# A change to a kernel

A Trainium2 kernel in raw Bass. Each change is traced through the code before it is run; then its result is given, and at the end why.

## The inputs

From the reference program:

~~~python
kernel_name = 'mk_hybrid_d1_jaxref_r8_d302f4'
~~~

The reference program's inputs, by name, type and shape:

~~~text
L0_attn_a_hidden_states: float32 [4, 256, 256]
L0_attn_a_in_proj_w: float32 [1344, 256]
L0_attn_a_conv_w: float32 [768, 4]
L0_attn_a_conv_b: float32 [768]
L0_attn_a_dt_bias: float32 [64]
L0_attn_a_A_log: float32 [64]
L0_attn_a_D: float32 [64]
L0_attn_a_norm_w: float32 [512]
L0_attn_a_out_proj_w: float32 [256, 512]
L0_attn_b_wq: float32 [256, 256]
L0_attn_b_wk: float32 [64, 256]
L0_attn_b_wv: float32 [64, 256]
L0_attn_b_wo: float32 [256, 256]
L0_ffn_router_w: float32 [8, 256]
L0_ffn_gate_up_proj: float32 [8, 256, 1024]
L0_ffn_down_proj: float32 [8, 512, 256]
L0_ffn_shared_gate_w: float32 [256, 512]
L0_ffn_shared_up_w: float32 [256, 512]
L0_ffn_shared_down_w: float32 [512, 256]
~~~

## The kernel

This version passes the check below. Parts that the changes do not touch are left out, as marked.

~~~python
from contextlib import ExitStack
import concourse.bass as bass
from concourse import mybir
from concourse.alu_op_type import AluOpType as ALU
F32 = mybir.dt.float32
BF16 = mybir.dt.bfloat16
I32 = mybir.dt.int32
U32 = mybir.dt.uint32
ACT = mybir.ActivationFunctionType
AX = mybir.AxisListType
P = 128
B, L, D = 4, 256, 256
TOK = B * L
NT = TOK // P
KD = D // P
EPS = 1e-5
E, FI = 8, 512
# ... lines 18 to 24 left out
    def step(self):
        self.n += 1
        return 1
def ffn_stage(nc, x, W, tag, load_behind=None):
    with ExitStack() as ctx:
# ... lines 30 to 33 left out
        def sem(name):
            return ctx.enter_context(nc.semaphore(tag + name))
        C = W["consts"]
        stats = sb("stats", [P, NT, 6])
        meanvar = sb("meanvar", [P, NT, 2])
        rstd = sb("rstd", [P, NT])
        vareps = sb("vareps", [P, NT])
        xn = sb("xn", [P, NT, D])
        xscaled = sb("xscaled", [P, NT, D])
        xnT = sb("xnT", [P, KD, TOK])
        logitT = sb("logitT", [E, TOK])
        logit = sb("logit", [P, NT, E])
        top = sb("top", [P, NT])
# ... lines 47 to 50 left out
        before = sb("before", [P, NT + 1, E])
# ... lines 52 to 72 left out
        dve_done = sem("dve_done")
        var_ready = sem("var_ready")
        rstd_ready = sem("rstd_ready")
        xn_ready = sem("xn_ready")
# ... lines 77 to 81 left out
        top_ready = sem("top_ready")
# ... lines 83 to 113 left out
        def _(sp):
# ... lines 115 to 130 left out
        def _(pool):
            pool.wait_ge(var_ready, 1)
            pool.tensor_tensor(rstd[:, :], vareps[:, :], C["minus_half"], ALU.pow).then_inc(rstd_ready, 1)
# ... lines 134 to 143 left out
        def _(dve):
# ... lines 145 to 166 left out
            dve.tensor_tensor(t3, onehot[:, :, :], C["weigh"], ALU.mult).then_inc(dve_done, own.step())
# ... lines 168 to 185 left out
            dve.tensor_tensor(t3, tiles_of[:, :].unsqueeze(1).broadcast_to([P, E, E]), C["upto"], ALU.mult).then_inc(dve_done, own.step())
            dve.wait_ge(dve_done, own.n)
            dve.tensor_reduce(tile_end[:, :], t3, AX.X, ALU.add).then_inc(dve_done, own.step())
            dve.wait_ge(dve_done, own.n)
            dve.tensor_tensor(base[:, :], tile_end[:, :], tiles_of[:, :], ALU.subtract).then_inc(dve_done, own.step())
            dve.tensor_tensor(rank[:, :, :], rank[:, :, :], before[:, 0:NT, :], ALU.add).then_inc(dve_done, own.step())
            dve.tensor_tensor(cmp[:, :, :], tile_end[0:1, :].unsqueeze(1).broadcast_to([1, NR, E]), C["tile_no"], ALU.is_le).then_inc(dve_done, own.step())
            dve.wait_ge(dve_done, own.n)
            dve.scalar_tensor_tensor(t3, base[:, :].unsqueeze(1).broadcast_to([P, NT, E]), float(P), rank[:, :, :], ALU.mult, ALU.add).then_inc(dve_done, own.step())
            dve.tensor_reduce(expf[:, :], cmp[:, :, :], AX.X, ALU.add).then_inc(dve_done, own.step())
            dve.wait_ge(dve_done, own.n)
            dve.tensor_tensor(rank[:, :, :], t3, onehot[:, :, :], ALU.mult).then_inc(dve_done, own.step())
            dve.tensor_scalar(expert[:, :], expf[:, :], float(E - 1), None, ALU.min).then_inc(dve_done, own.step())
            dve.wait_ge(dve_done, own.n)
            dve.tensor_reduce(slotf[:, :], rank[:, :, :], AX.X, ALU.add).then_inc(dve_done, own.step())
# ... lines 201 to 203 left out
            for t in range(NT):
                dve.tensor_scalar(xscaled[:, t, :], xn[:, t, :], score[:, t:t + 1], None, ALU.mult).then_inc(route_ready, 1)
            def step(j, u, jn):
                if NT <= jn + 1 < NJ:
                    r1 = j + 1 - NT
                    dve.wait_ge(xgT_in_psum, r1 + 1)
                    dve.wait_ge(gu_ready, j)
                    dve.tensor_copy(xgT[(u + 1) % 2][:, :, :], px[:, 0:D].rearrange("p (k n) -> p k n", k=KD)).then_inc(xgT_ready, 1)
                if jn < NJ:
                    dve.wait_ge(silu_ready, j + 1)
                    if jn >= 2:
                        dve.wait_ge(hT_in_psum, j - 1)
                    dve.tensor_tensor(h[u][:, :], sg[u][:, :], gu[u][:, FI:], ALU.mult).then_inc(h_ready, 1)
                if jn >= 2:
                    dve.wait_ge(y_in_psum, j - 1)
                    if jn - 2 < NT:
                        dve.tensor_tensor(x[:, jn - 2, :], x[:, jn - 2, :], pd[u][:, 0:D], ALU.add).then_inc(y_taken, 1)
                    else:
                        if jn - 2 >= NT + 2:
                            dve.wait_ge(y_stored[u], 8 * (j - (2 + NT + u)))
                        dve.tensor_copy(yout[u][:, :], pd[u][:, 0:D]).then_inc(y_taken, 1)
# ... lines 225 to 229 left out
        def _(act):
            for g in range(NT // 2):
                act.wait_ge(xnT_in_psum, g + 1)
                act.activation(xnT[:, :, 2 * g * P:2 * (g + 1) * P], gu[0][:, (g % 2) * 512:(g % 2) * 512 + 512].rearrange("p (k n) -> p k n", k=KD),
                               ACT.Copy).then_inc(xnT_ready, 1)
            act.wait_ge(top_ready, 1)
            act.activation(score[:, :], top[:, :], ACT.Sigmoid).then_inc(score_ready, 1)
            def step(j, u, jn):
                if jn < NJ:
                    act.wait_ge(gu_ready, j + 1)
                    if jn >= 2:
                        act.wait_ge(h_ready, j - 1)
                    act.activation(sg[u][:, :], gu[u][:, 0:FI], ACT.Silu).then_inc(silu_ready, 1)
                if 1 <= jn <= NJ:
                    act.wait_ge(hT_in_psum, j)
                    if jn >= 3:
                        act.wait_ge(y_in_psum, j - 2)
                    act.activation(hT[(u + 1) % 2][:, :, :], pt[:, :].rearrange("p (k n) -> p k n", k=KF), ACT.Copy).then_inc(hT_ready, 1)
            steps(act, step)
        @block.tensor
        def _(pe):
            ident = C["ident"]
            for t in range(NT):
# ... lines 253 to 255 left out
                pe.wait_ge(xn_ready, t + 1)
# ... lines 257 to 260 left out
            for half in range(2):
                pe.wait_ge(xnT_ready, 2 * (half + 1))
                for k in range(KD):
                    mm = pe.matmul(gu[1][0:E, half * 512:(half + 1) * 512], W["router"][:, k, :], xnT[:, k, half * 512:(half + 1) * 512],
                                   start=(k == 0), stop=(k == KD - 1))
            mm.then_inc(logitT_in_psum, 1)
            pe.wait_ge(logitT_ready, 1)
            for t in range(NT):
                mm = pe.transpose(px[:, t * E:(t + 1) * E], logitT[:, t * P:(t + 1) * P], ident[0:E, 0:E])
            mm.then_inc(logit_in_psum, 1)
            def ranks():
                pe.wait_ge(onehot_ready, 1)
                oh = onehot[:, :, :].rearrange("p t e -> p (t e)")
                pe.matmul(pd[0][:, 0:NT * E], C["below"], oh, start=True, stop=True)
                pe.matmul(pd[0][:, NT * E:2 * NT * E], C["ones"], oh, start=True, stop=True).then_inc(ranks_in_psum, 1)
            def step(j, u, jn):
                if NT <= jn + 1 < NJ:
                    v = (u + 1) % 2
                    pe.wait_ge(xg_loaded[v], 8 * (j + (3 - NT - v)))
                    if jn >= NT:
                        pe.wait_ge(xgT_ready, j + 1 - NT)
                    for k in range(KD):
                        mm = pe.transpose(px[:, k * P:(k + 1) * P], xg[v][:, k * P:(k + 1) * P], ident)
                    mm.then_inc(xgT_in_psum, 1)
                if jn < NJ:
                    if jn < NT:
                        e = SHARED
                        pe.wait_ge(xnT_ready, jn // 2 + 1)
                    else:
                        pe.wait_ge(xgT_ready, j - NT + 1)
                        if jn == NT:
                            pe.wait_ge(W["late_loads"][1], 32)
                        e = pe.value_load(expert[0:1, bass.ds(j - NT, 1)], min_val=0, max_val=E - 1)
                    if jn >= 2:
                        pe.wait_ge(h_ready, j - 1)
                    for half in range(2):
                        for k in range(KD):
                            lhsT = xnT[:, k, jn * P:(jn + 1) * P] if jn < NT else xgT[u][:, k, :]
                            rhs = W["gate_up"][:, bass.ds(e, 1), k, half * FI:(half + 1) * FI]
                            mm = pe.matmul(gu[u][:, half * FI:(half + 1) * FI], lhsT, rhs.rearrange("p a n -> p (a n)"), start=(k == 0), stop=(k == KD - 1))
                    mm.then_inc(gu_ready, 1)
                if jn >= 2:
                    pe.wait_ge(hT_ready, j - 1)
                    if jn == 2:
                        pe.wait_ge(W["late_loads"][0], 16)
                    if jn >= 4:
                        pe.wait_ge(y_taken, j - 3)
                    e = SHARED if jn - 2 < NT else pe.value_load(expert[0:1, bass.ds(j - 2 - NT, 1)], min_val=0, max_val=E - 1)
                    for k in range(KF):
                        mm = pe.matmul(pd[u][:, 0:D], hT[u][:, k, :], W["down"][:, bass.ds(e, 1), k, :].rearrange("p a n -> p (a n)"),
                                       start=(k == 0), stop=(k == KF - 1))
                    mm.then_inc(y_in_psum, 1)
                if 1 <= jn <= NJ:
                    pe.wait_ge(h_ready, j)
                    for k in range(KF):
                        mm = pe.transpose(pt[:, k * P:(k + 1) * P], h[(u + 1) % 2][:, k * P:(k + 1) * P], ident)
                    mm.then_inc(hT_in_psum, 1)
                if jn == 0:
                    ranks()
            steps(pe, step)
H, HKV, HD = 32, 8, 8
G, HALF, REP = HKV // 2, 2, H // HKV
TS = L // P
ROWS = 64
TYPES = 6
QKV = (H + 2 * HKV) * HD
QK = (H + HKV) * HD
def attention_stage(nc, x, W, tag):
    with ExitStack() as ctx:
# ... lines 330 to 333 left out
        def sem(name):
            return ctx.enter_context(nc.semaphore(tag + name))
        C = W["consts"]
        stats = sb("stats", [P, TS, 6])
        meanvar = sb("meanvar", [P, TS, 2])
        rstd = sb("rstd", [P, TS])
        vareps = sb("vareps", [P, TS])
        xn = sb("xn", [P, TS, D])
        xnT = sb("xnT", [P, KD, L])
        ropeA = sb("ropeA", [P, QK])
        ropeB = sb("ropeB", [P, QK])
        parts = sb("parts", [P, 3, QK], BF16)
        qs = sb("qs", [P, TS, H, ROWS], BF16)
        ks = sb("ks", [P, TS, HKV, ROWS], BF16)
        qTa = sb("qTa", [P, G * REP, L], BF16)
        qTb = [sb(f"qTb{i}", [P, G, REP, L], BF16) for i in range(2)]
        kz = [sb(f"kz{i}", [P, G, HALF, L], BF16) for i in range(2)]
        V = [sb(f"V{i}", [P, TS, HKV, 32]) for i in range(2)]
        top = sb("top", [P, TS, H])
        rest = sb("rest", [P, H])
        probs = [sb(f"probs{i}", [P, 2 * 512]) for i in range(2)]
        oT = sb("oT", [P, REP, P])
        recip = sb("recip", [P, REP, 4])
        y = sb("y", [P, TS, HKV, REP, HD])
        yT = sb("yT", [P, KD, P])
        identb = sb("identb", [P, P], BF16)
        hide = sb("hide", [P, HALF, P], BF16)
        sT = [ps(f"sT{i}", [P, 2 * 512]) for i in range(2)]
        po = ps("po", [P, 512])
# ... lines 363 to 377 stand in the diff
        oT_in_psum = sem("oT_in_psum")
        oT_ready = sem("oT_ready")
        o_in_psum = sem("o_in_psum")
        y_ready = sem("y_ready")
        yT_in_psum = sem("yT_in_psum")
# ... lines 383 to 448 stand in the diff
                    sn = sinT.rearrange("p (h j) -> p h j", j=2)
                    rb = ropeB[:, :].rearrange("p (h j) -> p h j", j=2)
                    dve.tensor_tensor(ropeA[:, :], src[:, 0:QK], cosT, ALU.mult).then_inc(dve_done, own.step())
                    dve.tensor_tensor(rb[:, :, 0], qk[:, :, 1], sn[:, :, 0], ALU.mult).then_inc(dve_done, own.step())
                    dve.tensor_tensor(rb[:, :, 1], qk[:, :, 0], sn[:, :, 1], ALU.mult).then_inc(dve_done, own.step())
# ... lines 454 to 460 stand in the diff
                        dve.wait_ge(q1_copied, TS * b + t)
                    dve.tensor_copy(parts[:, 0, :], ropeA[:, :]).then_inc(dve_done, own.step())
                    dve.wait_ge(dve_done, own.n)
                    dve.tensor_tensor(ropeB[:, :], ropeA[:, :], parts[:, 0, :], ALU.subtract).then_inc(dve_done, own.step())
                    dve.wait_ge(dve_done, own.n)
                    dve.tensor_copy(parts[:, 1, :], ropeB[:, :]).then_inc(dve_done, own.step())
                    dve.wait_ge(dve_done, own.n)
                    dve.tensor_tensor(parts[:, 2, :], ropeB[:, :], parts[:, 1, :], ALU.subtract).then_inc(parts_ready, 1)
                    dve.wait_ge(parts_ready, TS * b + t + 1)
                    q2 = parts[:, 1, 0:H * HD].rearrange("p (h d) -> p h d", d=HD).unsqueeze(2).broadcast_to([P, H, 2, HD])
                    dve.tensor_copy(qs[:, t, :, 3 * HD:5 * HD].rearrange("p h (r d) -> p h r d", d=HD), q2).then_inc(dve_done, own.step())
                    dve.tensor_copy(qs[:, t, :, 5 * HD:6 * HD], parts[:, 2, 0:H * HD].rearrange("p (h d) -> p h d", d=HD)).then_inc(dve_done, own.step())
                    dve.memset(qs[:, t, :, TYPES * HD:TYPES * HD + 3], 0.0).then_inc(dve_done, own.step())
                    kp = parts[:, :, H * HD:QK].rearrange("p r (h d) -> p h r d", d=HD)
# ... lines 475 to 505 stand in the diff
                    t = q // 2
                    pot = ot[:, :].rearrange("p (i k r) -> p i k r", i=REP, k=4)
                    dve.wait_ge(o_in_psum, q + 1)
                    dve.reciprocal(recip[:, :, :], pot[:, :, :, HD]).then_inc(dve_done, own.step())
                    dve.wait_ge(dve_done, own.n)
                    for k in range(4):
                        ins = dve.tensor_tensor(y[:, t % TS, 4 * (q % 2) + k, :, :], pot[:, :, k, 0:HD],
                                                recip[:, :, k].unsqueeze(2).broadcast_to([P, REP, HD]), ALU.mult)
                        if k < 3:
                            ins.then_inc(dve_done, own.step())
                    ins.then_inc(y_ready, 1)
                if u % 8 == 2 and u >= 10:
                    t = u // 8 - 1
                    dve.wait_ge(yT_in_psum, t + 1)
                    dve.tensor_copy(yT[:, :, :], ot[:, 0:KD * P].rearrange("p (k n) -> p k n", k=KD)).then_inc(yT_ready, 1)
                if u % 8 == 3 and u >= 11:
# ... lines 522 to 576 stand in the diff
                        mm = pe.transpose(out[:, g * P:(g + 1) * P], ks[:, t, 2 * g:2 * g + 2, :].rearrange("p h r -> p (h r)"), identb[:, :])
                if kind in ("qTa", "qTb"):
                    if kind == "qTa":
# ... lines 580 to 607 stand in the diff
                    pe.matmul(sT[u % 2][:, sbk * 512:(sbk + 1) * 512], kz[b % 2][:, kv // 2, kv % 2, sbk * P:(sbk + 1) * P],
                                   qTb[b % 2][:, kv // 2, :, tt * P:(tt + 1) * P], start=True, stop=(sbk < tt))
                pe.matmul(sT[u % 2][:, tt * 512:(tt + 1) * 512], hide[:, 0, :], identb[:, :].unsqueeze(1).broadcast_to([P, REP, P]),
                          start=False, stop=True).then_inc(scores_ready, 1)
            def weigh(u):
                b, s = u // NU, u % NU
                tt, kv = UNITS[s]
                pe.wait_ge(probs_ready, u + 1)
                if u % 4 == 0 and u >= 4:
                    pe.wait_ge(oT_ready, u // 4)
                rows = po[32 * (kv % 4):32 * (kv % 4) + 32, :]
                for sbk in range(tt + 1):
                    mm = pe.matmul(rows, V[b % 2][:, sbk, kv, :], probs[u % 2][:, sbk * 512:(sbk + 1) * 512], start=(sbk == 0), stop=(sbk == tt))
                mm.then_inc(pv_done, 1)
            def tail(u):
                if u % 4 == 1 and u >= 5:
                    q = u // 4 - 1
                    pe.wait_ge(oT_ready, q + 1)
                    if q >= 2 and q % 2 == 0:
                        pe.wait_ge(x_ready, q // 2)
                    if q % 2 == 1:
                        pe.wait_ge(y_ready, q)
                    for i in range(REP):
                        mm = pe.transpose(ot[:, i * P:(i + 1) * P], oT[:, i, :], ident)
                    mm.then_inc(o_in_psum, 1)
                if u % 8 == 2 and u >= 10:
                    t = u // 8 - 1
                    pe.wait_ge(y_ready, 2 * t + 2)
                    flat = y[:, t % TS, :, :, :].rearrange("p h i d -> p (h i d)")
                    for k in range(KD):
                        mm = pe.transpose(ot[:, k * P:(k + 1) * P], flat[:, k * P:(k + 1) * P], ident)
                    mm.then_inc(yT_in_psum, 1)
                if u % 8 == 3 and u >= 11:
                    t = u // 8 - 1
                    pe.wait_ge(yT_ready, t + 1)
# ... lines 643 to 658 stand in the diff
NB = CB_ + 2
NCH = L // Q
CPT = P // Q
HG = HEADS // CPT
PAD = TAPS - 1
def ssd_stage(nc, x, W, tag, load):
    with ExitStack() as ctx:
        def sb(name, shape, dt=F32):
            return ctx.enter_context(nc.sbuf_tensor(tag + name, shape, dt))
        def ps(name, shape, dt=F32):
            return ctx.enter_context(nc.psum_tensor(tag + name, shape, dt))
        def sem(name):
            return ctx.enter_context(nc.semaphore(tag + name))
        C = W["consts"]
        stats = sb("stats", [P, NT, 6])
        meanvar = sb("meanvar", [P, NT, 2])
        rstd = sb("rstd", [P, NT])
        vareps = sb("vareps", [P, NT])
        xnT = sb("xnT", [P, KD, TOK])
# ... lines 678 to 680 left out
        CT = [sb(f"CT{i}", [P, L]) for i in range(2)]
# ... lines 682 to 685 left out
        dAq = sb("dAq", [P, B * NCH, HG])
# ... lines 687 to 696 left out
        S = [sb(f"S{i}", [P, D_IN]) for i in range(2)]
# ... lines 698 to 708 left out
        xn = gates[:, :, :, :].rearrange("p i t (u n) -> p (i t u) n", n=D)
        dtabs, dtpos, dtT = y1, y2, Sd
        pf = [ps(f"pf{i}", [P, 512]) for i in range(2)]
# ... lines 712 to 716 left out
        dve_done = sem("dve_done")
        act_done = sem("act_done")
        prepared = sem("prepared")
        var_ready = sem("var_ready")
        rstd_ready = sem("rstd_ready")
        xn_ready = sem("xn_ready")
        front_in_psum = sem("front_in_psum")
        taken = {"act": sem("taken_by_act"), "dve": sem("taken_by_dve")}
# ... lines 725 to 751 left out
        SEQ = ([("xnT", 0, q, "act", -1) for q in range(NT // 2)] + [("dtT", 0, 0, "act", -1)]
# ... lines 753 to 756 left out
        for nb in range(1, B):
# ... lines 758 to 761 left out
        GO = {g: [n for n, f in enumerate(SEQ) if f[4] == g] for g in range(-1, B * NCH + 4)}
        def take_no(n):
            who = SEQ[n][3]
            return taken[who], sum(f[3] == who for f in SEQ[:n + 1])
        def place(kind, b, t=0):
            return next(n for n, f in enumerate(SEQ) if f[:3] == (kind, b, t))
        NG = B * NCH
        SLOTS = range(-1, NG + 4)
# ... lines 770 to 774 left out
        def _(sp):
            load(sp)
        @block.gpsimd
        def _(pool):
# ... lines 779 to 781 left out
            pool.wait_ge(var_ready, 1)
            pool.tensor_tensor(rstd[:, :], vareps[:, :], C["minus_half"], ALU.pow).then_inc(rstd_ready, 1)
# ... lines 784 to 788 left out
            for g in SLOTS:
                if 0 <= g < NG:
                    if g >= 2:
                        pool.wait_ge(seg_ready, g - 1)
                    pool.tensor_tensor(spread[g % 2][:, :, :], dAq[:, g, :].unsqueeze(2).broadcast_to([P, HG, Q]),
                                       C["tri"].unsqueeze(1).broadcast_to([P, HG, Q]), ALU.mult).then_inc(spread_ready, 1)
                g1 = g - 1
                if 0 <= g1 < NG and 1 <= g1 % NCH < NCH - 1:
# ... lines 797 to 799 left out
                    pool.tensor_tensor(Sd[:, :].rearrange("p (h d) -> p h d", d=PD), S[c % 2][:, :].rearrange("p (h d) -> p h d", d=PD),
                                       dec, ALU.mult).then_inc(decayed, 1)
                T = tile_at(g, 2)
                if T is not None:
                    pool.wait_ge(msq_ready, T + 1)
                    pool.tensor_tensor(rms[:, :], msq[:, :], C["minus_half"][:, 0:1], ALU.pow).then_inc(rms_ready, 1)
        @block.vector
        def _(dve):
            own = Steps()
            dve.memset(W["zeros"], 0.0).then_inc(W["zeros_ready"], 1)
            for t in range(NT):
                if t % 2 == 0:
                    dve.wait_ge(W["loaded"]["x"][t // 2], 16)
                dve.bn_stats(stats[:, t, :], x[:, t, :]).then_inc(dve_done, own.step())
            dve.wait_ge(dve_done, own.n)
            for t in range(NT):
                dve.bn_aggr(meanvar[:, t, :], stats[:, t, :]).then_inc(dve_done, own.step())
            dve.wait_ge(dve_done, own.n)
            dve.tensor_scalar(vareps[:, :], meanvar[:, :, 1], EPS, None, ALU.add).then_inc(var_ready, 1)
            dve.wait_ge(rstd_ready, 1)
            for t in range(NT):
                dve.tensor_scalar(xn[:, t, :], x[:, t, :], meanvar[:, t, 0:1], rstd[:, t:t + 1],
                                  ALU.subtract, ALU.mult).then_inc(xn_ready, 1)
            dve.wait_ge(act_done, 1)
            dve.tensor_scalar(negA[:, :], Arow[:, :], -1.0, None, ALU.mult).then_inc(dve_done, own.step())
# ... lines 825 to 827 left out
            def front(n):
                kind, b, t = SEQ[n][:3]
                src = pf[n % 2]
                if kind == "dtT":
                    dve.wait_ge(soft_ready, 1)
                    dve.tensor_tensor(dtT[:, :], dtT[:, :], dtpos[:, :], ALU.add).then_inc(dtT_ready, 1)
# ... lines 834 to 891 left out
            for g in SLOTS:
# ... lines 893 to 900 left out
                if 0 <= g1 < NG and g1 % NCH < NCH - 1:
                    b, c = g1 // NCH, g1 % NCH
                    no = b * (NCH - 1) + c + 1
# ... lines 904 to 945 left out
        def _(act):
# ... lines 947 to 949 left out
            def front(n):
                kind, b, t, who, _ = SEQ[n]
                src = pf[n % 2]
                if who == "act":
                    act.wait_ge(front_in_psum, n + 1)
                    tk = take_no(n)[0]
# ... lines 956 to 976 left out
                if kind == "gate":
                    act.activation(gate[b % 2][:, t, :], src[:, :], ACT.Silu).then_inc(tk, 1)
                    if t == 1:
                        for m in range(NB):
                            act.wait_ge(conv_ready, NB * b + m + 1)
                            dst = conv[:, m, :] if m <= CB_ else CT[b % 2][:, :]
# ... lines 983 to 1015 left out
        def _(pe):
            ident = C["ident"]
            pe.wait_ge(W["loaded"]["common"], 16)
            def front(n):
                kind, b, t = SEQ[n][:3]
                dst = pf[n % 2]
# ... lines 1022 to 1064 left out
            for g in SLOTS:
# ... lines 1066 to 1071 left out
                if 0 <= g1 < NG:
                    b, c = g1 // NCH, g1 % NCH
                    T, c4 = g1 // CPT, c % CPT
                    if c < NCH - 1:
                        no = b * (NCH - 1) + c
# ... lines 1077 to 1114 left out
COMMON = [("ident", P), ("ones", P), ("below", P), ("minus_half", NT), ("weigh", NT * E), ("steps", E * NT),
# ... lines 1116 to 1120 left out
def views(buffer, fields):
    got, at = {}, 0
# ... lines 1123 to 1127 left out
    return sum(width for _, width in fields)
def hybrid_layer(nc, hidden, ssd_in, ssd_out, qkv, wo, gate_up, down, router, common, for_ssd, for_att, out):
    slots_x = nc.dram_tensor("slots_x", [NR * P, D], F32).ap()
    slots_y = nc.dram_tensor("slots_y", [NR * P, D], F32).ap()
    with ExitStack() as ctx:
        def sb(stack, name, shape):
            return stack.enter_context(nc.sbuf_tensor(name, shape, F32))
        def sem(name):
            return ctx.enter_context(nc.semaphore(name))
# ... lines 1137 to 1148 left out
        C = views(common_sb, COMMON)
# ... lines 1150 to 1152 left out
        W = dict(consts=C, slots_x=slots_x, slots_y=slots_y, gate_up=gate_up_sb, router=router_sb)
        with ExitStack() as ssd_ctx:
# ... lines 1155 to 1174 left out
            with nc.Block() as block:
                @block.sync
                def _(sp):
# ... lines 1178 to 1196 left out
        with nc.Block() as block:
            @block.sync
            def _(sp):
# ... lines 1200 to 1202 left out
        with nc.Block() as block:
            @block.sync
            def _(sp):
                sp.dma_start(out, x[:, :, :]).then_inc(stored, 16)
                sp.wait_ge(stored, 16)
def kernel(**inputs):
# ... lines 1209 to 1216 left out
    same = k[:, None] // Q == k[None, :] // Q
    tables = {
        "ident": np.eye(P), "ones": np.ones((P, P)), "below": k[:, None] < k[None, :],
        "minus_half": np.full((P, NT), -0.5),
        "weigh": np.tile(float(E) - np.arange(E), (P, NT)),
# ... lines 1222 to 1258 left out
    for name, a in arrays.items():
        feed[name] = np.ascontiguousarray(a)
        args.append(nc.dram_tensor(name, feed[name].shape, mybir.dt.from_np(feed[name].dtype), kind="ExternalInput").ap())
    args.append(nc.dram_tensor("out", (P, NT, D), F32, kind="ExternalOutput").ap())
# ... lines 1263 to 1265 left out
~~~

## The check

Each version is built for the chip and then run in the instruction-level simulator with its race detector on. The run must end, and the outputs must be finite and agree with the reference within bounds. A version can fail by a data race, a semaphore race, a deadlock, NaN or inf, wrong values, a read of memory that it has not written, or a refusal by the build. The simulator fills memory that was never written with NaN and refuses most reads of bytes that still belong to an earlier tile.

## Change 1, to the kernel above

~~~diff
--- before.py
+++ after.py
@@ -363,15 +363,18 @@
         pf = [ps(f"pf{i}", [P, 512]) for i in range(2)]
         ot = ps("ot", [P, 512])
         dve_done = sem("dve_done")
+        blank = sem("blank")
         var_ready = sem("var_ready")
         rstd_ready = sem("rstd_ready")
         xn_ready = sem("xn_ready")
         front_in_psum = sem("front_in_psum")
-        front_taken = sem("front_taken")
+        taken = {"act": sem("taken_by_act"), "dve": sem("taken_by_dve")}
         parts_ready = sem("parts_ready")
         q1_copied = sem("q1_copied")
+        tables_ready = sem("tables_ready")
+        kz_half = sem("kz_half")
         rows_ready = sem("rows_ready")
-        max_rows_ready = sem("max_rows_ready")
+        max_rows_ready = [sem(f"max_rows_ready{t}") for t in range(TS)]
         scores_ready = sem("scores_ready")
         probs_ready = sem("probs_ready")
         pv_done = sem("pv_done")
@@ -383,66 +386,82 @@
         yT_ready = sem("yT_ready")
         wo_in_psum = sem("wo_in_psum")
         x_ready = sem("x_ready")
-        FRONT = ([("xnT", t, 0) for t in range(TS)] + [("qkv", t, 0) for t in range(TS)]
-                 + [(kind, t, n) for t in range(TS) for kind, n in (("kT", 0), ("qTa", 0), ("qTa", 1))]
-                 + [("max0", 0, n) for n in range(G * REP // 2)] + [("max1", 1, n) for n in range(G * REP)]
-                 + [("qTb", t, n) for t in range(TS) for n in range(2)])
-        NF = len(FRONT)
         UNITS = [(tt, kv) for tt in range(TS) for kv in range(HKV)]
         NU = len(UNITS)
         LAST = 4
-        PIECES = [[] for _ in range(NU)]
-        for n in range(NF):
-            PIECES[min(NU - 1, n * NU // NF)].append(n)
-        def slots():
-            yield from ((-1, s, PIECES[s]) for s in range(NU))
-            for b in range(B):
-                for s in range(NU + (LAST if b == B - 1 else 0)):
-                    yield b, s, PIECES[s] if b < B - 1 and s < NU else []
+        SLOTS = range(-1, B * NU + LAST)
+        SEQ = []
+        def pieces(kind, b, t, who, slots_of_parts):
+            SEQ.extend((kind, b, t, m, who, g) for m, g in enumerate(slots_of_parts))
+        for nb in range(B):
+            s0 = (nb - 1) * NU if nb else None
+            at = (lambda *gs: [-1] * len(gs)) if nb == 0 else (lambda *gs: [s0 + g for g in gs])
+            pieces("xnT", nb, 0, "act", at(1))
+            pieces("xnT", nb, 1, "act", at(1))
+            pieces("qkv", nb, 0, "dve", at(2))
+            pieces("kT", nb, 0, "act", at(4))
+            pieces("qTa", nb, 0, "act", at(4, 4))
+            pieces("max0", nb, 0, "dve", at(5, 5, 5, 5, 6, 6, 6, 6))
+            pieces("qTb", nb, 0, "act", at(8, 8))
+            at = (lambda *gs: [g[1] for g in gs]) if nb == 0 else (lambda *gs: [s0 + g[0] for g in gs])
+            pieces("qkv", nb, 1, "dve", at((9, 0)))
+            pieces("kT", nb, 1, "act", at((11, 1)))
+            pieces("qTa", nb, 1, "act", at((11, 1), (11, 1)))
+            pieces("max1", nb, 1, "dve", at(*((12 + m // 2, 2 + m // 3) for m in range(G * REP))))
+            pieces("qTb", nb, 1, "act", at((21, 7), (21, 7)))
+        SEQ.sort(key=lambda f: f[5])
+        GO = {g: [n for n, f in enumerate(SEQ) if f[5] == g] for g in SLOTS}
+        NORM_AT = {-1: [0, 1], **{b * NU + NU - 1: [b + 2] for b in range(B - 2)}}
+        def take_no(n):
+            who = SEQ[n][4]
+            return taken[who], sum(f[4] == who for f in SEQ[:n + 1])
+        def place(*piece):
+            return next(n for n, f in enumerate(SEQ) if f[:4] == piece)
         def unit(b, s):
             return b * NU + s
         block = ctx.enter_context(nc.Block())
         @block.gpsimd
         def _(pool):
-            for b, s, pieces in slots():
-                for n in pieces:
-                    if FRONT[n][:2] == ("xnT", 0):
-                        pool.wait_ge(var_ready, b + 2)
-                        pool.tensor_tensor(rstd[:, :], vareps[:, :], C["minus_half"][:, 0:TS], ALU.pow).then_inc(rstd_ready, 1)
+            for b in range(B):
+                pool.wait_ge(var_ready, b + 1)
+                pool.tensor_tensor(rstd[:, :], vareps[:, :], C["minus_half"][:, 0:TS], ALU.pow).then_inc(rstd_ready, 1)
+                if b == 0:
+                    for i in range(2):
+                        pool.memset(kz[i][:, :, :, :], 0.0).then_inc(blank, 1)
+                        pool.memset(V[i][:, :, :, HD + 1:], 0.0).then_inc(blank, 1)
         @block.vector
         def _(dve):
             own = Steps()
-            dve.tensor_copy(identb[:, :], C["ident"]).then_inc(dve_done, own.step())
-            dve.tensor_copy(hide[:, :, :], C["hide"].unsqueeze(1).broadcast_to([P, HALF, P])).then_inc(dve_done, own.step())
-            dve.memset(qs[:, :, :, :], 0.0).then_inc(dve_done, own.step())
-            dve.memset(ks[:, :, :, :], 0.0).then_inc(dve_done, own.step())
+            def normalise(b):
+                for q in range(TS):
+                    dve.bn_stats(stats[:, q, :], x[:, TS * b + q, :]).then_inc(dve_done, own.step())
+                dve.wait_ge(dve_done, own.n)
+                for q in range(TS):
+                    dve.bn_aggr(meanvar[:, q, :], stats[:, q, :]).then_inc(dve_done, own.step())
+                dve.wait_ge(dve_done, own.n)
+                dve.tensor_scalar(vareps[:, :], meanvar[:, :, 1], EPS, None, ALU.add).then_inc(var_ready, 1)
+                dve.wait_ge(rstd_ready, b + 1)
+                if b >= 1:
+                    dve.wait_ge(front_in_psum, place("xnT", b - 1, 1, 0) + 1)
+                for q in range(TS):
+                    dve.tensor_scalar(xn[:, q, :], x[:, TS * b + q, :], meanvar[:, q, 0:1], rstd[:, q:q + 1],
+                                      ALU.subtract, ALU.mult).then_inc(xn_ready, 1)
+            normalise(0)
+            dve.tensor_copy(identb[:, :], C["ident"]).then_inc(tables_ready, 1)
+            dve.tensor_copy(hide[:, :, :], C["hide"].unsqueeze(1).broadcast_to([P, HALF, P])).then_inc(tables_ready, 1)
+            dve.memset(qs[:, :, :, TYPES * HD:], 0.0).then_inc(tables_ready, 1)
+            dve.memset(ks[:, :, :, TYPES * HD + 3:], 0.0).then_inc(tables_ready, 1)
+            dve.memset(ks[:, :, :, TYPES * HD:TYPES * HD + 3], 1.0).then_inc(tables_ready, 1)
             for i in range(2):
-                dve.memset(kz[i][:, :, :, :], 0.0).then_inc(dve_done, own.step())
-                dve.memset(V[i][:, :, :, :], 0.0).then_inc(dve_done, own.step())
-            dve.wait_ge(dve_done, own.n)
-            dve.memset(ks[:, :, :, TYPES * HD:TYPES * HD + 3], 1.0).then_inc(dve_done, own.step())
-            for i in range(2):
-                dve.memset(V[i][:, :, :, HD:HD + 1], 1.0).then_inc(dve_done, own.step())
-            dve.wait_ge(dve_done, own.n)
-            def front(b, n):
-                kind, t, m = FRONT[n]
+                dve.memset(V[i][:, :, :, HD:HD + 1], 1.0).then_inc(tables_ready, 1)
+            dve.wait_ge(tables_ready, 7)
+            def front(n):
+                kind, b, t, m, who, _ = SEQ[n]
+                if who != "dve":
+                    return
                 src = pf[n % 2]
-                seen = NF * b + n + 1
-                if (kind, t) == ("xnT", 0):
-                    for q in range(TS):
-                        dve.bn_stats(stats[:, q, :], x[:, TS * b + q, :]).then_inc(dve_done, own.step())
-                    dve.wait_ge(dve_done, own.n)
-                    for q in range(TS):
-                        dve.bn_aggr(meanvar[:, q, :], stats[:, q, :]).then_inc(dve_done, own.step())
-                    dve.wait_ge(dve_done, own.n)
-                    dve.tensor_scalar(vareps[:, :], meanvar[:, :, 1], EPS, None, ALU.add).then_inc(var_ready, 1)
-                    dve.wait_ge(rstd_ready, b + 1)
-                    for q in range(TS):
-                        dve.tensor_scalar(xn[:, q, :], x[:, TS * b + q, :], meanvar[:, q, 0:1], rstd[:, q:q + 1],
-                                          ALU.subtract, ALU.mult).then_inc(xn_ready, 1)
-                dve.wait_ge(front_in_psum, seen)
-                if kind == "xnT":
-                    dve.tensor_copy(xnT[:, :, t * P:(t + 1) * P], src[:, 0:KD * P].rearrange("p (k n) -> p k n", k=KD)).then_inc(front_taken, 1)
+                dve.wait_ge(front_in_psum, n + 1)
+                tk, no = take_no(n)
                 if kind == "qkv":
                     cosT, sinT = C["cos"][:, t, :], C["sin"][:, t, :]
                     qk = src[:, 0:QK].rearrange("p (h j) -> p h j", j=2)
@@ -454,7 +473,7 @@
                     if b >= 2:
                         dve.wait_ge(pv_done, unit(b - 1, 0))
                     dve.wait_ge(dve_done, own.n)
-                    dve.tensor_copy(V[b % 2][:, t, :, 0:HD], src[:, QK:QKV].rearrange("p (h d) -> p h d", d=HD)).then_inc(front_taken, 1)
+                    dve.tensor_copy(V[b % 2][:, t, :, 0:HD], src[:, QK:QKV].rearrange("p (h d) -> p h d", d=HD)).then_inc(tk, 1)
                     dve.tensor_tensor(ropeA[:, :], ropeA[:, :], ropeB[:, :], ALU.add).then_inc(dve_done, own.step())
                     dve.wait_ge(dve_done, own.n)
                     if TS * b + t >= 1:
@@ -475,31 +494,20 @@
                     dve.tensor_copy(ks[:, t, :, 0:3 * HD].rearrange("p h (r d) -> p h r d", d=HD), kp).then_inc(dve_done, own.step())
                     dve.tensor_copy(ks[:, t, :, 3 * HD:5 * HD].rearrange("p h (r d) -> p h r d", d=HD), kp[:, :, 0:2, :]).then_inc(dve_done, own.step())
                     dve.tensor_copy(ks[:, t, :, 5 * HD:6 * HD], kp[:, :, 0, :]).then_inc(rows_ready, 1)
-                if kind == "kT":
-                    if b >= 2:
-                        dve.wait_ge(scores_ready, unit(b - 1, 0))
-                    kT = src[:, 0:G * P // 2].bitcast(BF16).rearrange("p (g n) -> p g n", g=G)
-                    dve.tensor_copy(kz[b % 2][0:ROWS, :, 0, t * P:(t + 1) * P], kT[0:ROWS]).then_inc(dve_done, own.step())
-                    dve.tensor_copy(kz[b % 2][ROWS:P, :, 1, t * P:(t + 1) * P], kT[ROWS:P]).then_inc(front_taken, 1)
-                if kind in ("qTa", "qTb"):
-                    if kind == "qTb" and b >= 2:
-                        dve.wait_ge(scores_ready, unit(b - 1, 0))
-                    dst = qTa if kind == "qTa" else qTb[b % 2][:, :, :, :].rearrange("p g i n -> p (g i) n")
-                    dve.tensor_copy(dst[:, 8 * m:8 * m + 8, t * P:(t + 1) * P], src[:, :].bitcast(BF16).rearrange("p (g n) -> p g n", g=8)).then_inc(front_taken, 1)
                 if kind == "max0":
-                    dve.tensor_reduce(top[:, 0, 4 * m:4 * m + 4], src[:, :].rearrange("p (h s) -> p h s", h=4), AX.X, ALU.max).then_inc(front_taken, 1)
+                    dve.tensor_reduce(top[:, 0, 4 * m:4 * m + 4], src[:, :].rearrange("p (h s) -> p h s", h=4), AX.X, ALU.max).then_inc(tk, 1)
                 if kind == "max1":
-                    dve.tensor_reduce(top[:, 1, 2 * m:2 * m + 2], src[:, :].rearrange("p (h s) -> p h s", h=2), AX.X, ALU.max).then_inc(front_taken, 1)
+                    dve.tensor_reduce(top[:, 1, 2 * m:2 * m + 2], src[:, :].rearrange("p (h s) -> p h s", h=2), AX.X, ALU.max).then_inc(tk, 1)
                 if (kind == "max0" and m == G * REP // 2 - 1) or (kind == "max1" and m == G * REP - 1):
                     at = TYPES * HD
-                    dve.wait_ge(front_taken, seen)
+                    dve.wait_ge(tk, no)
                     dve.tensor_scalar(qs[:, t, :, at], top[:, t, :], -1.0, None, ALU.mult).then_inc(dve_done, own.step())
                     dve.wait_ge(dve_done, own.n)
                     dve.scalar_tensor_tensor(rest[:, :], top[:, t, :], -1.0, qs[:, t, :, at], ALU.mult, ALU.subtract).then_inc(dve_done, own.step())
                     dve.wait_ge(dve_done, own.n)
                     dve.tensor_copy(qs[:, t, :, at + 1], rest[:, :]).then_inc(dve_done, own.step())
                     dve.wait_ge(dve_done, own.n)
-                    dve.tensor_tensor(qs[:, t, :, at + 2], rest[:, :], qs[:, t, :, at + 1], ALU.subtract).then_inc(max_rows_ready, 1)
+                    dve.tensor_tensor(qs[:, t, :, at + 2], rest[:, :], qs[:, t, :, at + 1], ALU.subtract).then_inc(max_rows_ready[t], 1)
             def tail(u):
                 if u % 4 == 1 and u >= 5:
                     q = u // 4 - 1
@@ -522,55 +530,81 @@
                     t = u // 8 - 1
                     dve.wait_ge(wo_in_psum, t + 1)
                     dve.tensor_tensor(x[:, t, :], x[:, t, :], ot[:, 0:D], ALU.add).then_inc(x_ready, 1)
-            for b, s, pieces in slots():
-                for n in pieces:
-                    front(b + 1, n)
-                if b >= 0:
-                    tail(unit(b, s))
+            for g in SLOTS:
+                for n in GO[g]:
+                    front(n)
+                for b in NORM_AT.get(g, []):
+                    if b >= 1:
+                        normalise(b)
+                if g >= 0:
+                    tail(g)
         @block.scalar
         def _(act):
-            for b, s, pieces in slots():
-                if b >= 0 and s < NU:
-                    u = unit(b, s)
-                    tt = UNITS[s][0]
-                    act.wait_ge(scores_ready, u + 1)
-                    if u >= 2:
-                        act.wait_ge(pv_done, u - 1)
-                    act.activation(probs[u % 2][:, 0:(tt + 1) * 512], sT[u % 2][:, 0:(tt + 1) * 512], ACT.Exp).then_inc(probs_ready, 1)
-                for n in pieces:
-                    kind, t, m = FRONT[n]
-                    if kind == "qkv":
-                        act.wait_ge(parts_ready, TS * (b + 1) + t + 1)
-                        if b + 1 >= 1:
-                            act.wait_ge(front_in_psum, NF * (b + 1))
-                        q1 = parts[:, 0, 0:H * HD].rearrange("p (h d) -> p h d", d=HD).unsqueeze(2).broadcast_to([P, H, 3, HD])
-                        act.activation(qs[:, t, :, 0:3 * HD].rearrange("p h (r d) -> p h r d", d=HD), q1, ACT.Copy).then_inc(q1_copied, 1)
-                u = unit(b, s)
-                if b >= 0 and u % 4 == 0 and u >= 4:
-                    q = u // 4 - 1
-                    act.wait_ge(pv_done, u)
+            def copy_q1(n):
+                kind, b, t = SEQ[n][:3]
+                if kind == "qkv":
+                    act.wait_ge(parts_ready, TS * b + t + 1)
+                    if b >= 1:
+                        act.wait_ge(front_in_psum, place("qTb", b - 1, t, 1) + 1)
+                    q1 = parts[:, 0, 0:H * HD].rearrange("p (h d) -> p h d", d=HD).unsqueeze(2).broadcast_to([P, H, 3, HD])
+                    act.activation(qs[:, t, :, 0:3 * HD].rearrange("p h (r d) -> p h r d", d=HD), q1, ACT.Copy).then_inc(q1_copied, 1)
+            def front(n):
+                kind, b, t, m, who, _ = SEQ[n]
+                if who != "act":
+                    return
+                src = pf[n % 2]
+                act.wait_ge(front_in_psum, n + 1)
+                tk = take_no(n)[0]
+                if kind in ("kT", "qTb") and b >= 2:
+                    act.wait_ge(scores_ready, (b - 1) * NU)
+                if kind == "xnT":
+                    act.activation(xnT[:, :, t * P:(t + 1) * P], src[:, 0:KD * P].rearrange("p (k n) -> p k n", k=KD), ACT.Copy).then_inc(tk, 1)
+                if kind == "kT":
+                    act.wait_ge(blank, 1 + 2 * (b % 2))
+                    kT = src[:, 0:G * P // 2].bitcast(BF16).rearrange("p (g n) -> p g n", g=G)
+                    act.activation(kz[b % 2][0:ROWS, :, 0, t * P:(t + 1) * P], kT[0:ROWS], ACT.Copy).then_inc(kz_half, 1)
+                    act.activation(kz[b % 2][ROWS:P, :, 1, t * P:(t + 1) * P], kT[ROWS:P], ACT.Copy).then_inc(tk, 1)
+                if kind in ("qTa", "qTb"):
+                    dst = qTa if kind == "qTa" else qTb[b % 2][:, :, :, :].rearrange("p g i n -> p (g i) n")
+                    act.activation(dst[:, 8 * m:8 * m + 8, t * P:(t + 1) * P], src[:, :].bitcast(BF16).rearrange("p (g n) -> p g n", g=8), ACT.Copy).then_inc(tk, 1)
+            for g in SLOTS:
+                if 0 <= g < B * NU:
+                    tt = UNITS[g % NU][0]
+                    act.wait_ge(scores_ready, g + 1)
+                    if g >= 2:
+                        act.wait_ge(pv_done, g - 1)
+                    act.activation(probs[g % 2][:, 0:(tt + 1) * 512], sT[g % 2][:, 0:(tt + 1) * 512], ACT.Exp).then_inc(probs_ready, 1)
+                if g >= 1:
+                    for n in GO[g - 1]:
+                        copy_q1(n)
+                for n in GO[g]:
+                    if g == -1:
+                        copy_q1(n)
+                    front(n)
+                if g % 4 == 0 and g >= 4:
+                    q = g // 4 - 1
+                    act.wait_ge(pv_done, g)
                     if q >= 1:
                         act.wait_ge(o_in_psum, q)
                     act.activation(oT[:, :, :], po[:, :].rearrange("p (i t) -> p i t", i=REP), ACT.Copy).then_inc(oT_ready, 1)
         @block.tensor
         def _(pe):
             ident = C["ident"]
-            pe.wait_ge(dve_done, 11)
-            def front(b, n):
-                kind, t, m = FRONT[n]
+            def front(n):
+                kind, b, t, m = SEQ[n][:4]
                 dst = pf[n % 2]
-                seen = NF * b + n
-                if seen >= 2:
-                    pe.wait_ge(front_taken, seen - 1)
+                if n >= 2:
+                    pe.wait_ge(*take_no(n - 2))
                 if kind == "xnT":
                     pe.wait_ge(xn_ready, TS * b + t + 1)
                     for k in range(KD):
                         mm = pe.transpose(dst[:, k * P:(k + 1) * P], xn[:, t, k * P:(k + 1) * P], ident)
                 if kind == "qkv":
-                    pe.wait_ge(front_taken, NF * b + t + 1)
+                    pe.wait_ge(*take_no(place("xnT", b, t, 0)))
                     for k in range(KD):
                         mm = pe.matmul(dst[:, 0:QKV], xnT[:, k, t * P:(t + 1) * P], W["qkv"][:, k, :], start=(k == 0), stop=(k == KD - 1))
                 if kind == "kT":
+                    pe.wait_ge(tables_ready, 7)
                     pe.wait_ge(rows_ready, TS * b + t + 1)
                     out = dst[:, 0:G * P // 2].bitcast(BF16)
                     for g in range(G):
@@ -580,28 +614,31 @@
                         pe.wait_ge(rows_ready, TS * b + t + 1)
                         pe.wait_ge(q1_copied, TS * b + t + 1)
                     else:
-                        pe.wait_ge(max_rows_ready, TS * b + t + 1)
+                        pe.wait_ge(max_rows_ready[t], b + 1)
                     out = dst[:, :].bitcast(BF16)
                     for g in range(8):
                         w = 8 * m + g
                         mm = pe.transpose(out[:, g * P:(g + 1) * P], qs[:, t, 2 * w:2 * w + 2, :].rearrange("p h r -> p (h r)"), identb[:, :])
                 if kind == "max0":
                     if m == 0:
-                        pe.wait_ge(front_taken, NF * b + FRONT.index(("qTa", 1, 1)) + 1)
+                        pe.wait_ge(blank, 2 + 2 * (b % 2))
+                        pe.wait_ge(*take_no(place("qTa", b, 0, 1)))
                     for w in range(2):
                         pair = 2 * m + w
                         out = dst[:, w * 256:(w + 1) * 256]
                         pe.matmul(out, qTa[:, pair, 0:P], kz[b % 2][:, pair // REP, :, 0:P], start=True, stop=False)
                         mm = pe.matmul(out, identb[:, :], hide[:, :, :], start=False, stop=True)
                 if kind == "max1":
+                    if m == 0:
+                        pe.wait_ge(*take_no(place("qTa", b, 1, 1)))
                     pe.matmul(dst[:, :], qTa[:, m, P:2 * P], kz[b % 2][:, m // REP, :, :], start=True, stop=False)
                     mm = pe.matmul(dst[:, :].rearrange("p (h s) -> p h s", h=2)[:, :, P:2 * P], identb[:, :], hide[:, :, :], start=False, stop=True)
                 mm.then_inc(front_in_psum, 1)
             def scores(b, s):
                 u = unit(b, s)
                 tt, kv = UNITS[s]
-                if s == 0:
-                    pe.wait_ge(front_taken, NF * (b + 1))
+                if s in (0, HKV):
+                    pe.wait_ge(*take_no(place("qTb", b, tt, 1)))
                 if u >= 2:
                     pe.wait_ge(probs_ready, u - 1)
                 for sbk in range(tt + 1):
@@ -643,16 +680,15 @@
                     for k in range(KD):
                         mm = pe.matmul(ot[:, 0:D], yT[:, k, :], W["wo"][:, k, :], start=(k == 0), stop=(k == KD - 1))
                     mm.then_inc(wo_in_psum, 1)
-            for b, s, pieces in slots():
-                if b >= 0 and s < NU:
-                    scores(b, s)
-                for n in pieces:
-                    front(b + 1, n)
-                if b >= 0:
-                    u = unit(b, s)
-                    if 1 <= u <= B * NU:
-                        weigh(u - 1)
-                    tail(u)
+            for g in SLOTS:
+                if 0 <= g < B * NU:
+                    scores(g // NU, g % NU)
+                for n in GO[g]:
+                    front(n)
+                if 1 <= g <= B * NU:
+                    weigh(g - 1)
+                if g >= 1:
+                    tail(g)
 D_IN, HEADS, PD, NS, TAPS = 512, 64, 8, 128, 4
 Q = 32
 CB_ = D_IN // P
~~~

### Trace

1. The diff in order.
 - Semaphores: `blank`, `tables_ready` and `kz_half` are new. `front_taken` becomes `taken["act"]` and `taken["dve"]`. `max_rows_ready` becomes one semaphore per t.
 - Schedule: `FRONT`, `PIECES` and `slots()` give way to `SEQ`, `GO`, `NORM_AT`, `take_no`, `place`, with SLOTS = -1..67 (B=4, NU=16, LAST=4).
 - GpSimd: pow per batch, plus memsets of `kz[i]` and `V[i][..., HD+1:]`.
 - Vector: `normalise(b)`, narrower memsets of `qs`, `ks`, `V`; it keeps qkv, max0 and max1 and loses the xnT, kT, qTa, qTb copies.
 - Scalar: takes those copies out of `pf`, into `xnT`, `kz`, `qTa`, `qTb`; `copy_q1` is moved.
 - Tensor: new waits through `take_no`, `tables_ready` and `blank`; the `scores` gate applies at s in (0, 8).

2. Schedule by hand. Batch 0: slot -1 holds xnT×2, qkv0, kT0, qTa0×2, max0×8, qTb0×2. Slot 0 has qkv1, slot 1 kT1 and qTa1×2, slots 2..7 max1 (2+15//3=7), slot 7 qTb1×2. Batch 1 has s0=0: xnT at 1, qkv0 at 2, kT0 and qTa0 at 4, max0 at 5 and 6, qTb0 at 8, qkv1 at 9, kT1 and qTa1 at 11, max1 at 12..19, qTb1 at 21. Batch 3 has s0=32 and ends at 53, inside SLOTS. The sort is stable, so batch 0 precedes batch 1 inside a slot, and Vector, Scalar and Tensor walk `GO[g]` in SEQ order.

3. Counters under interleaving. max0 of batch 1 finishes at slot 6, before max1 of batch 0 at slot 7. Could one count confuse them? `max_rows_ready[t]` is per t, and PE waits `b + 1` on it, so no. The qkv order is (0,0), (0,1), (1,0) at slot 2, (1,1) at 9, (2,0) at 18, (2,1) at 25; `TS * b + t + 1` therefore stays monotone for `rows_ready`, `parts_ready` and `q1_copied`. Each `taken` semaphore is raised by one engine, once per piece: the first kT half raises `kz_half`, only the second raises `tk`. Nothing waits on `kz_half`; the wait on `tk` covers both halves, as the Trainium skill gives ScalarE a strict FIFO. Each remaining semaphore also has a single incrementing engine.

4. `pf` banks. Piece n writes `pf[n % 2]` after `pe.wait_ge(*take_no(n - 2))`, which counts up to that piece on whichever engine took it. qkv raises `tk` at the V copy, after `dve.wait_ge(dve_done, own.n)` for the rope reads of the same bank. Scalar and Vector may read `pf` together, but then in different banks. The PSUM tensors touched keep their names and sizes.

5. First writers after the narrower memsets. `qs` columns 48: are zeroed; 0:24 come from `copy_q1`, 24:40 and 40:48 from qkv. `ks` 0:24, 24:40, 40:48 come from qkv, 48:51 are ones, 51: zeros. `V` has 0:8 from qkv, 8 from Vector, 9: from Pool. Seven instructions raise `tables_ready` (identb, hide, qs, ks, ks, V0, V1), which equals the 7 awaited. PE awaits it at kT, before any use of `identb`, `hide` or `ks`; earlier xnT uses `C["ident"]`. No byte is read unwritten.

6. Pool memsets. Order: kz0, V0, kz1, V1, so `blank` is 1, 2, 3, 4. Could a memset erase a kT copy? Scalar waits `1 + 2 * (b % 2)`, that is 1 for kz0 and 3 for kz1. PE waits 2 or 4 at max0 m=0, ahead of every `weigh` on that V. Skill text says consecutive Pool instructions are not a barrier among Q7 cores, but completion needs all eight, each serving instructions in turn; no memset reads another's output. Vector's V writes touch other columns. Both memsets are SBUF only.

7. Reuse of SBUF across batches, with PE's matmuls completing in program order by the Trainium skill.
 - `xnT`: Scalar's write for batch 1 (slot 1) waits `front_in_psum` n+1, past qkv(0,1) at slot 0; batch 2 at 17 is past slot 9.
 - `qTa`, t=0 columns: batch 1 at slot 4 against max0 readers at -1; t=1 columns: 11 against ≤7, and batch 2's 27 against ≤19.
 - `qs`, `ks`: Vector's qkv(1,1) at 9 is past qTb(0,1) at 7; qkv(2,1) at 25 is past 21. `copy_q1` waits on `place("qTb", b - 1, t, 1) + 1` itself.
 - `kz`, `qTb`: for b=2 Scalar waits `scores_ready` ≥ 16, so all batch 0 scores are done, and max1 of batch 0 (≤7) was issued earlier.
 - `V`: b=2 waits `pv_done` ≥ 16.
 - `parts`: qkv waits `q1_copied` of the preceding tile.

8. `normalise`. Does batch 1, at slot -1, trample `xn`, `rstd` or `vareps`? `xn` waits `place("xnT", 0, 1, 0) + 1` = 2, after both transposes. `vareps` is rewritten after the prior `rstd_ready` wait. Pool rewrites `rstd` at `var_ready` 2, raised by a later Vector instruction that follows the xn writes and two completion waits. Batches 2 and 3 run at slots 15 and 31, two slots ahead of their xnT at 17 and 33. Their x tiles, 2b and 2b+1, are not yet changed by `tail`.

9. Data reaching the matmuls. max0 waits qTa(b,0,1), behind kT0 on Scalar; max1 waits qTa(b,1,1), behind kT1. Scores s=0 wait qTb(b,0,1) and read only block 0; s=8 waits qTb(b,1,1). For b=1 these sit at slots 8 and 21 against scores at 16 and 24; for b=0 at -1 and 7 against 0 and 8. Is V ordered before `weigh`? kT waits `rows_ready`, raised by Vector after the V copy of that tile.

10. Cycles, slot 1. PE: scores(1), kT(0,1), qTa needing `q1_copied` 2, xnT(1,·), then weigh(0). Scalar: Exp(1) needing only scores(1), `copy_q1` of slot 0's qkv, then its fronts; none needs weigh(0). Exp(2) needs `pv_done` 1, from PE slot 1. Vector leaves slot -1 after `rstd_ready` 2, which needs only Pool's four memsets. Slot -1 on Scalar calls `copy_q1` in sequence, between xnT and kT, so qTa is not starved. In the middle, Vector's slot 18 V wait needs 16 `pv_done`, given at PE slot 16. At slot 64 the oT copy waits `pv_done` 64 from weigh(63) in PE's slot 64; the last tail at 67 runs.

11. Operands on Scalar. Reads are fp32 or bf16 views of PSUM, which the Trainium skill allows at element alignment; outputs are SBUF, with starts at partitions 0 and 64. Copy keeps the bf16 pieces exact, and fp32 stays fp32, so the values should be as before.

12. Weighing: no fault was found. The riskiest new access is Scalar's kT copy into `kz` beside Pool's blanking, closed by `act.wait_ge(blank, 1 + 2 * (b % 2))` and PE's `blank` wait. The interleaved max rows are closed by `max_rows_ready[t]`. The forecast is a pass.

Verdict before the run: it passes the check (chance of passing: 88 in 100).

### Result

The version passed the check.

## Why change 1 passed

A near version failed with a data race:

~~~text
RaceCondition: Serialization hazard (Pool instruction with Q7 core 4 writing SBUF partitions 64-79 then Pool instruction with Q7 core 0 writing SBUF partitions 64-79): the earlier instruction is Pool instruction #96 and engine Pool is only synchronized with Pool instructions through #95 when the current instruction issues; two Q7 cores both reading, or both writing, the same 16 SBUF partitions at the same time can corrupt data and hang the Pool engine (seen on trn2 hardware). Make the Pool engine wait for the earlier instruction's completion before it issues the current one.
Earlier instruction:
[cut]
~~~

From that version to this one (the hunks that bear on the fault; 4 others are left out):

~~~diff
--- before.py
+++ after.py
@@ -429,6 +428,5 @@
                 if b == 0:
                     for i in range(2):
-                        pool.memset(kz[i][ROWS:P, :, 0, :], 0.0).then_inc(blank, 1)
-                        pool.memset(kz[i][0:ROWS, :, 1, :], 0.0).then_inc(blank, 1)
+                        pool.memset(kz[i][:, :, :, :], 0.0).then_inc(blank, 1)
                         pool.memset(V[i][:, :, :, HD + 1:], 0.0).then_inc(blank, 1)
         @block.vector
@@ -563,4 +561,5 @@
                     act.activation(xnT[:, :, t * P:(t + 1) * P], src[:, 0:KD * P].rearrange("p (k n) -> p k n", k=KD), ACT.Copy).then_inc(tk, 1)
                 if kind == "kT":
+                    act.wait_ge(blank, 1 + 2 * (b % 2))
                     kT = src[:, 0:G * P // 2].bitcast(BF16).rearrange("p (g n) -> p g n", g=G)
                     act.activation(kz[b % 2][0:ROWS, :, 0, t * P:(t + 1) * P], kT[0:ROWS], ACT.Copy).then_inc(kz_half, 1)
@@ -623,5 +622,5 @@
                 if kind == "max0":
                     if m == 0:
-                        pe.wait_ge(blank, 6)
+                        pe.wait_ge(blank, 2 + 2 * (b % 2))
                         pe.wait_ge(*take_no(place("qTa", b, 0, 1)))
                     for w in range(2):
~~~

The easiest place to break was the Pool blanking, where instructions run back to back with no wait between them. The printed lines `pool.memset(kz[i][:, :, :, :], 0.0)`, `pool.memset(V[i][:, :, :, HD + 1:], 0.0)` and the `rstd` pow all start at partition 0 and span all 128 partitions. Core k therefore always serves the same 16 partitions, and its own in-order work separates them.

The near version had `pool.memset(kz[i][ROWS:P, :, 0, :], 0.0)`, which starts at partition 64. Cores are counted from the operand's start, so core 0 then writes 64-79, which core 4 writes in any full-span instruction. The message names exactly that: core 4, then core 0, both on 64-79, with Pool synchronized only through #95. The earlier instruction #96 is cut off; it is likely the pow just before the first kz memset; the V memset before the second does not fit, because no wait in that loop could have synchronized Pool through the instruction just before it. The deciding rule comes from the message.

Blanking the whole of `kz` now covers halves that Scalar fills. `act.wait_ge(blank, 1 + 2 * (b % 2))` orders that: kz0 is blanked at 1, kz1 at 3. PE's `pe.wait_ge(blank, 2 + 2 * (b % 2))` covers V as well.

The trace in hindsight. Step 6 decided it, with counts of `blank` that recount correctly and the remark that each core serves instructions in turn. It closed the Scalar-against-Pool risk properly, but did not ask whether every Pool operand starts at the same partition, which is what the near version broke. Step 10 is false at "needs only Pool's four memsets": `rstd_ready` 2 also needs `pool.wait_ge(var_ready, b + 1)` at 2 and the second pow. Vector raises `var_ready` 2 earlier in `normalise(1)`, so no cycle follows. The pass settles for the simulator the slot order and the moved Scalar copies; none of it was run on a chip.

To carry over. When Pool instructions run back to back without a wait, compare the start partitions of their operands: a slice starting at 64 gives partitions to a different Q7 core than a full-span operand does. When a blanking memset is widened to full span, check that each engine filling part of that buffer waits for it.
